# Pacing of row-arrival forwarding in the edge gathers of both GNN layers by a count of issued gathers

A Trainium2 kernel in raw Bass, reviewed for correctness before it was run.

## The reference

~~~python
import numpy as np
import jax
import jax.numpy as jnp
def _softmax(x, axis=-1):
    return jax.nn.softmax(x, axis=axis)
def _gelu(x):
    return jax.nn.gelu(x, approximate=True)
def _silu(x):
    return jax.nn.silu(x)
def _sigmoid(x):
    return jax.nn.sigmoid(x)
def _layernorm(x, axis=-1, eps=1e-05):
    m = jnp.mean(x, axis=axis, keepdims=True)
    v = jnp.var(x, axis=axis, keepdims=True)
    return (x - m) / jnp.sqrt(v + eps)
def _scatter_add(tgt, idx, src, axis=0):
    return tgt.at[idx].add(src)
def _segment_sum(src, seg, n):
    return jax.ops.segment_sum(src, seg, n)
kernel_name = 'mk_gnn_ffn_d1_gnn_r8_4796fd'
def setup_inputs(seed: int=0):
    np.random.seed(seed)
    _w = jnp.asarray
    def _rec_inputs():
        import jax
        import jax.numpy as jnp
        _gk = jax.random.key(seed)
        x = -8.776e-05 + 1 * jax.random.normal(jax.random.fold_in(_gk, 1), (6250, 512), jnp.float32)
        src = jax.random.randint(jax.random.fold_in(_gk, 2), (100000,), 0, 6250, jnp.int32)
        dst = jax.random.randint(jax.random.fold_in(_gk, 3), (100000,), 0, 6250, jnp.int32)
        _o = jnp.argsort(dst, stable=True)
        src = src[_o]
        dst = dst[_o]
        return (x, src, dst)
    x, src, dst = _rec_inputs()
    def _L0_gnn_setup():
        import jax, jax.numpy as jnp
        import numpy as np
        N, E, D = (1250, 20000, 512)
        def _sage_layer(h, src, dst, W_self, W_neigh, b, n_nodes):
            agg = jax.ops.segment_sum(h[src], dst, num_segments=n_nodes)
            deg = jax.ops.segment_sum(jnp.ones_like(dst, dtype=h.dtype), dst, num_segments=n_nodes)
            h_neigh = agg / jnp.maximum(deg, 1.0)[:, None]
            return jax.nn.relu(h @ W_self + h_neigh @ W_neigh + b)
        key = jax.random.key(seed)
        ks = jax.random.split(key, 8)
        scale = 1.0 / np.sqrt(D)
        return {'feats': jax.random.normal(ks[0], (N, D), dtype=jnp.float32), 'src': jax.random.randint(ks[1], (E,), 0, N, dtype=jnp.int32), 'dst': jax.random.randint(ks[2], (E,), 0, N, dtype=jnp.int32), 'W_self1': jax.random.normal(ks[3], (D, D), dtype=jnp.float32) * scale, 'W_neigh1': jax.random.normal(ks[4], (D, D), dtype=jnp.float32) * scale, 'b1': jnp.zeros((D,), dtype=jnp.float32), 'W_self2': jax.random.normal(ks[5], (D, D), dtype=jnp.float32) * scale, 'W_neigh2': jax.random.normal(ks[6], (D, D), dtype=jnp.float32) * scale, 'b2': jnp.zeros((D,), dtype=jnp.float32)}
    _L0_gnn_all = _L0_gnn_setup()
    _L0_gnn_in = {k: v for k, v in _L0_gnn_all.items() if k in ('W_self1', 'W_neigh1', 'b1', 'W_self2', 'W_neigh2', 'b2')}
    del _L0_gnn_all
    def _L0_ffn_setup():
        import jax, jax.numpy as jnp
        import numpy as np
        EPS = 1e-05
        TOP_K = 2
        def _moe_forward(x, Wg, W1, b1, W2, b2, gamma, beta):
            B, S, D = x.shape
            xf = x.reshape(-1, D)
            logits = xf @ Wg
            topv, topi = jax.lax.top_k(logits, TOP_K)
            gate_w = jax.nn.softmax(topv, axis=-1)
            h = jax.nn.relu(jnp.einsum('td,edh->teh', xf, W1) + b1[None])
            y = jnp.einsum('teh,ehd->ted', h, W2) + b2[None]
            mu = jnp.mean(y, axis=-1, keepdims=True)
            var = jnp.mean((y - mu) ** 2, axis=-1, keepdims=True)
            y = (y - mu) / jnp.sqrt(var + EPS) * gamma[None] + beta[None]
            y_sel = jnp.take_along_axis(y, topi[:, :, None], axis=1)
            out = jnp.sum(gate_w[:, :, None] * y_sel, axis=1)
            return out.reshape(B, S, D)
        key = jax.random.key(seed)
        ks = jax.random.split(key, 8)
        B, S, D, H, E = (4, 256, 512, 512, 8)
        sd = lambda fan_in: 1.0 / np.sqrt(fan_in)
        x = jax.random.normal(ks[0], (B, S, D), dtype=jnp.float32)
        Wg = jax.random.uniform(ks[1], (D, E), jnp.float32, -sd(D), sd(D))
        W1 = jax.random.uniform(ks[2], (E, D, H), jnp.float32, -sd(D), sd(D))
        b1 = jax.random.uniform(ks[3], (E, H), jnp.float32, -sd(D), sd(D))
        W2 = jax.random.uniform(ks[4], (E, H, D), jnp.float32, -sd(H), sd(H))
        b2 = jax.random.uniform(ks[5], (E, D), jnp.float32, -sd(H), sd(H))
        gamma = jnp.ones((E, D), jnp.float32)
        beta = jnp.zeros((E, D), jnp.float32)
        return {'x': x, 'Wg': Wg, 'W1': W1, 'b1': b1, 'W2': W2, 'b2': b2, 'gamma': gamma, 'beta': beta}
    _L0_ffn_all = _L0_ffn_setup()
    _L0_ffn_in = {k: v for k, v in _L0_ffn_all.items() if k in ('Wg', 'W1', 'b1', 'W2', 'b2', 'gamma', 'beta')}
    del _L0_ffn_all
    return {'x': x, 'src': src, 'dst': dst, 'L0_gnn_W_self1': _L0_gnn_in['W_self1'], 'L0_gnn_W_neigh1': _L0_gnn_in['W_neigh1'], 'L0_gnn_b1': _L0_gnn_in['b1'], 'L0_gnn_W_self2': _L0_gnn_in['W_self2'], 'L0_gnn_W_neigh2': _L0_gnn_in['W_neigh2'], 'L0_gnn_b2': _L0_gnn_in['b2'], 'L0_ffn_Wg': _L0_ffn_in['Wg'], 'L0_ffn_W1': _L0_ffn_in['W1'], 'L0_ffn_b1': _L0_ffn_in['b1'], 'L0_ffn_W2': _L0_ffn_in['W2'], 'L0_ffn_b2': _L0_ffn_in['b2'], 'L0_ffn_gamma': _L0_ffn_in['gamma'], 'L0_ffn_beta': _L0_ffn_in['beta']}
def reference(x, src, dst, L0_gnn_W_self1, L0_gnn_W_neigh1, L0_gnn_b1, L0_gnn_W_self2, L0_gnn_W_neigh2, L0_gnn_b2, L0_ffn_Wg, L0_ffn_W1, L0_ffn_b1, L0_ffn_W2, L0_ffn_b2, L0_ffn_gamma, L0_ffn_beta):
    import jax
    import jax.numpy as jnp
    def _L0_gnn_ref(feats, src, dst, W_self1, W_neigh1, b1, W_self2, W_neigh2, b2):
        import jax, jax.numpy as jnp
        import numpy as np
        N, E, D = (1250, 20000, 512)
        def _sage_layer(h, src, dst, W_self, W_neigh, b, n_nodes):
            agg = jax.ops.segment_sum(h[src], dst, num_segments=n_nodes)
            deg = jax.ops.segment_sum(jnp.ones_like(dst, dtype=h.dtype), dst, num_segments=n_nodes)
            h_neigh = agg / jnp.maximum(deg, 1.0)[:, None]
            return jax.nn.relu(h @ W_self + h_neigh @ W_neigh + b)
        n_nodes = feats.shape[0]
        h = _sage_layer(feats, src, dst, W_self1, W_neigh1, b1, n_nodes)
        h = _sage_layer(h, src, dst, W_self2, W_neigh2, b2, n_nodes)
        return h
    def _L0_ffn_ref(x, Wg, W1, b1, W2, b2, gamma, beta):
        import jax, jax.numpy as jnp
        import numpy as np
        EPS = 1e-05
        TOP_K = 2
        def _moe_forward(x, Wg, W1, b1, W2, b2, gamma, beta):
            B, S, D = x.shape
            xf = x.reshape(-1, D)
            logits = xf @ Wg
            topv, topi = jax.lax.top_k(logits, TOP_K)
            gate_w = jax.nn.softmax(topv, axis=-1)
            h = jax.nn.relu(jnp.einsum('td,edh->teh', xf, W1) + b1[None])
            y = jnp.einsum('teh,ehd->ted', h, W2) + b2[None]
            mu = jnp.mean(y, axis=-1, keepdims=True)
            var = jnp.mean((y - mu) ** 2, axis=-1, keepdims=True)
            y = (y - mu) / jnp.sqrt(var + EPS) * gamma[None] + beta[None]
            y_sel = jnp.take_along_axis(y, topi[:, :, None], axis=1)
            out = jnp.sum(gate_w[:, :, None] * y_sel, axis=1)
            return out.reshape(B, S, D)
        return _moe_forward(x, Wg, W1, b1, W2, b2, gamma, beta)
    x = x + _L0_gnn_ref(_layernorm(x, axis=-1), src, dst, L0_gnn_W_self1, L0_gnn_W_neigh1, L0_gnn_b1, L0_gnn_W_self2, L0_gnn_W_neigh2, L0_gnn_b2)
    x = x + _L0_ffn_ref(_layernorm(x, axis=-1)[None], L0_ffn_Wg, L0_ffn_W1, L0_ffn_b1, L0_ffn_W2, L0_ffn_b2, L0_ffn_gamma, L0_ffn_beta)[0]
    return x
_drawn_inputs = setup_inputs
def setup_inputs(seed=0):
    import zlib
    import numpy as np
    out = dict(_drawn_inputs(seed))
    spreads = {'L0_gnn_b1': (0.0, 0.1),
     'L0_gnn_b2': (0.0, 0.1),
     'L0_ffn_gamma': (1.0, 0.2),
     'L0_ffn_beta': (0.0, 0.1)}
    factors = {}
    for name, (base, spread) in spreads.items():
        noise = np.random.default_rng([zlib.crc32(name.encode()), seed]).standard_normal(out[name].shape)
        drawn = base * np.exp(spread * noise) if base else spread * noise
        out[name] = jnp.asarray(drawn.astype(out[name].dtype))
    for name, factor in factors.items():
        out[name] = (out[name] * factor).astype(out[name].dtype)
    return out
~~~

## The kernel before

This version passed the check below.

Parts that the change does not touch are left out, as marked.

~~~python
from contextlib import ExitStack
import numpy as np
import concourse.bass as bass
from concourse import mybir
F32 = mybir.dt.float32
F32R = mybir.dt.float32r
I32 = mybir.dt.int32
U32 = mybir.dt.uint32
ALU = mybir.AluOpType
ACT = mybir.ActivationFunctionType
AX = mybir.AxisListType
P = 128
N, D, E = 6250, 512, 100000
NE = 8
KC = D // P
NT = -(-N // P)
LAST = N - P
EPS = 1e-5
PACK = 1024
ST = 17
RING = 6
EB, EP = 7, 112
ET = EB * EP
ETP = ET + ST
FAR = 1.0e6
TT = -(-E // P)
SLOTS = 28
FLY = 14
BATCH = 4
assert SLOTS % FLY == 0 and SLOTS % BATCH == 0
LAG = ST + BATCH - 1
assert LAG % BATCH == 0 and SLOTS > LAG + BATCH
SELW = 3
WHOLE = (2, 5, 8, 11, 14)
NSPLIT = ST - len(WHOLE)
NSEL = -(-ST // SELW)
LN_ROWS = 4
LN_CH = -(-N // (P * LN_ROWS))
LN_BUF = 4
LN_LEFT = N - (LN_CH - 1) * P * LN_ROWS
assert 0 < LN_LEFT <= P
WSPLIT_AT = 6
TE = NT + 1
REGION = TE * P
COLS = NE * TE
DUP = NT * P - N
MID = N // 2
AHEAD = 2
LEAST = 2
YT = 2 * NT + LEAST * NE + 1
TQ = YT + 1
LQ = AHEAD + YT + TE
NB = NE * KC
def start_of(g):
    return min(g * P, LAST)
def build(nc, x, src, dst, w_self1, w_neigh1, b1, w_self2, w_neigh2, b2, Wg, W1, eb1, W2, eb2, gamma, beta, out):
    xn_d = nc.dram_tensor("xn_scratch", (N, D), F32, kind="Internal").ap()
    h1_d = nc.dram_tensor("h1_scratch", (N, D), F32, kind="Internal").ap()
    xn2_d = nc.dram_tensor("xn2_scratch", (N, D), F32, kind="Internal").ap()
    gate_d = nc.dram_tensor("gate_scratch", (N, NE), F32, kind="Internal").ap()
    wsplit_d = nc.dram_tensor("expert_weights_scratch", (NB, P, 2, 2, D), F32, kind="Internal").ap()
    with ExitStack() as ctx:
        def sem(name):
            return ctx.enter_context(nc.semaphore(name))
        def sbc(c, name, shape, dt=F32):
            return c.enter_context(nc.sbuf_tensor(name, shape, dt))
        def sb(name, shape, dt=F32):
            return sbc(ctx, name, shape, dt)
        ident = sb("ident", [P, P])
        upper = sb("upper", [P, P])
        row0 = sb("row0", [P, P])
        onesq = sb("onesq", [P, P])
        iota = sb("iota", [P, P])
        srcT = sb("srcT", [P, ETP], I32)
        dstT = sb("dstT", [P, ETP])
        start_col = sb("start_col", [P, NT + 1])
        iota_g = sb("iota_g", [P, 2, P])
        rdeg = sb("rdeg", [P, NT])
        zero2 = sb("zero2", [2, P], F32R)
        zero_row = sb("zero_row", [2, 2], F32R)
        one2 = sb("one2", [2, P], F32R)
        ones_col = sb("ones_col", [P, 2], F32R)
        eps_col = sb("eps_col", [P, 1])
        rsel = sb("rsel", [2, 2])
        rseli = sb("rseli", [2, 2], I32)
        tab_tile = sb("tab_tile", [1, NT], I32)
        tab_need = sb("tab_need", [1, ET // BATCH], I32)
        tab_extra = sb("tab_extra", [1, NT + 1], I32)
        tab_tiles = sb("tab_tiles", [1, NE + 1], I32)
        tab_end = sb("tab_end", [1, 2], I32)
        tab_use = sb("tab_use", [1, TQ], I32)
        rank0 = sb("rank0", [P, NE, TE])
        iota_c = sb("iota_c", [P, COLS])
        idcode = sb("idcode", [P, NT])
        id_two = sb("id_two", [P, 2, 2], F32R)
        nobody = sb("nobody", [P, NT])
        tri = sb("tri", [P, NE, NE])
        lstq = sb("lstq", [P, LQ], I32)
        validq = sb("validq", [P, LQ])
        b1T = sb("b1T", [P, NE, KC])
        b1_rows = sb("b1_rows", [NB, P])
        wts_all = sb("wts", [P, 4, 2, KC, D], F32R)
        wts = [wts_all[:, 2 * i:2 * i + 2] for i in range(2)]
        wts_e = wts_all[:].rearrange("p a h k n -> p (a h k n)").rearrange(
            "p (r k h m n) -> p r k h m n", r=2, k=KC, h=2, m=2)
        store_all = sb("store_all", [P, 32, D])
        rows, w_raw = store_all[:, 0:SLOTS], store_all[:, 24:32].rearrange("p (m k) n -> p m k n", m=2)
        raw_blocks = store_all[:, SLOTS:SLOTS + 2]
        bias_all = sb("bias", [2, 2, D], F32R)
        bias = [bias_all[:, i, :] for i in range(2)]
# ... lines 111 to 219 left out
            m_gs = sbc(c3, "m_gs", [P, 1])
            idx_x = sbc(c3, "idx_x", [P, 1], I32)
            idx_g = sbc(c3, "idx_g", [P, 1], I32)
            idx_s = sbc(c3, "idx_s", [P, 1], I32)
            nrow = sbc(c3, "nrow", [P, NE])
            valid = sbc(c3, "valid", [P, NE, TE])
            ntile = sbc(c3, "ntile", [P, NE])
            t_tri = sbc(c3, "t_tri", [P, NE, NE])
            tcum = sbc(c3, "tcum", [P, NE])
            t_cmp = sbc(c3, "t_cmp", [1, TQ, NE])
            t_e = sbc(c3, "t_e", [1, TQ])
            lst_d = sbc(c3, "lst_d", [P, NE, TE])
            lst_0 = sbc(c3, "lst_0", [P, NE])
            lall = sbc(c3, "lall", [P, NE, TE + 1])
            lst_v = sbc(c3, "lst_v", [P, NE, TE])
            lst = sbc(c3, "lst", [P, NE, TE], I32)
            gap = sbc(c3, "gap", [P, NT])
            gexp = sbc(c3, "gexp", [P, NT])
            gsum = sbc(c3, "gsum", [P, NT])
            g0 = sbc(c3, "g0", [P, NT])
            g1 = sbc(c3, "g1", [P, NT])
            gm = sbc(c3, "gm", [P, NT, NE])
            gm1 = sbc(c3, "gm1", [P, NT, NE])
        ps = ctx.enter_context(nc.psum_tensor("ps", [P, 8, 512], F32))
        aT_p, sT_p, dense_p, xT_p = (ps[:, i, :] for i in range(2, 6))
        lg_p, pre_p, lst_p = ps[:, 6, 0:NE], ps[:, 6, P:P + 2 * NE], ps[:, 7, 0:COLS]
        other_p, spare_p = ps[:, 6, 2 * P:2 * P + NE], ps[:, 7, COLS:COLS + 2 * NE].rearrange("p (e j) -> p e j", j=2)
        def agg_of(g):
            return ps[:, g % 2, :] if isinstance(g, int) else \
                ps[:, bass.ds(g % 2, 1), :].rearrange("p a d -> p (a d)")
        def deg_of(g):
            return ps[:, 6 + g % 2, 0:2] if isinstance(g, int) else \
                ps[:, bass.ds(g % 2 + 6, 1), 0:2].rearrange("p a d -> p (a d)")
        mxT_p, mh_p, mhT_p, my_p = (ps[:, i, :] for i in range(4))
        s_const = sem("s_const")
        s_constv = sem("s_constv")
        s_ln_in = [sem(f"s_ln_in{i}") for i in range(LN_BUF)]
        s_ln_st = sem("s_ln_st")
        s_ln_mv = sem("s_ln_mv")
        s_ln_std = sem("s_ln_std")
        s_ln_r = sem("s_ln_r")
        s_ln_b = sem("s_ln_b")
        s_ln_out = sem("s_ln_out")
        s_xn = [sem(f"s_xn{i}") for i in range(LN_BUF)]
        s_edges = sem("s_edges")
        s_tab = sem("s_tab")
        s_tabT = sem("s_tabT")
        s_raw = sem("s_raw")
        s_brow = sem("s_brow")
        s_wset = sem("s_wset")
        s_wg = sem("s_wg")
        s_b1P = sem("s_b1P")
        s_wraw = sem("s_wraw")
        s_wh = sem("s_wh")
        s_wl = sem("s_wl")
        s_wst = sem("s_wst")
        s_expert = [sem(f"s_expert{i}") for i in range(2)]
        s_whi = sem("s_whi")
        s_wlo = sem("s_wlo")
        s_bstep = sem("s_bstep")
        s_passed = sem("s_passed")
        s_gate = sem("s_gate")
        s_gate_st = sem("s_gate_st")
        s_pick = sem("s_pick")
        s_lst = sem("s_lst")
        names = ("iota sel arr slot hi lo seg hix lox segx node rdeg0 rdeg evac aggT aggHi aggLo self selfT selfHi "
                 "selfLo selfUsed dense res store xt bst mv std rstd nmr xn2 xT xTc logit lg mx ix e01 mask pref "
                 "run prod pos posi rowi rowf colf oh listed xst").split()
        L = [{n: sem(f"s{l + 1}_{n}") for n in names if (n[:4] != "rdeg" if l else n not in
              ("xt bst mv std rstd nmr xn2 xT xTc logit lg mx ix e01 mask pref run prod pos "
               "posi rowi rowf colf oh listed xst").split())} for l in range(2)]
        s_rows = [sem(f"s_rows{k}") for k in range(FLY)]
        s_cnt = sem("s_cnt")
        M = {n: sem(f"m_{n}") for n in ("x xT xHi xLo h hc hT hr hHi hLo y yb bst mv std r rg b norm gam out "
                                        "g gs idx idxg idxs scat").split()}
        CONST, CONSTV = 25, 24
        SPARE = 6
        TAB_DONE = 36
        NEED_DONE = 34
        EXPERT = 16 * (KC + 3)
        GATED = 9
        CNT_DONE = 11
        block = ctx.enter_context(nc.Block())
        def value(eng, cell, top):
            return eng.value_load(cell, min_val=0, max_val=top)
        def all_tiles(eng):
            return eng.value_load(tab_tiles[0:1, NE:NE + 1], min_val=2 * NT, max_val=YT - 2)
        def last_but_one(eng):
            return eng.value_load(tab_end[0:1, 0:1], min_val=2 * NT - 2, max_val=YT - 4)
        def weights_hi(act, n, par):
            act.wait_ge(s_raw, n * 32 + 32)
            for m in range(2):
                act.activation(wts[par][:, m, 0], w_raw[:, m], ACT.Copy).then_inc(s_whi, 1)
        def weights_lo(dve, n, par):
            for m in range(2):
                dve.wait_ge(s_whi, n * 2 + m + 1)
                dve.tensor_tensor(wts[par][:, m, 1], w_raw[:, m], wts[par][:, m, 0].bitcast(F32),
                                  ALU.subtract).then_inc(s_wlo, 1)
        def ln_part(t, c):
            return t[:, :] if c < LN_CH - 1 else t[0:LN_LEFT, 0:1]
        def ln_rows(c):
            return range(LN_ROWS if c < LN_CH - 1 else 1)
        def all_xn(eng):
            for i in range(LN_BUF):
                eng.wait_ge(s_xn[i], 16 * len(range(i, LN_CH, LN_BUF)))
        def biases(dve):
            dve.wait_ge(s_brow, 32)
            dve.tensor_copy(bias_all[:], bias_raw[:]).then_inc(s_bstep, 1)
            dve.wait_ge(s_bstep, 1)
            dve.tensor_scalar(bias_t[:], bias_all[:].bitcast(F32), rsel[:, 1:2], None, ALU.mult).then_inc(s_bstep, 1)
            dve.tensor_scalar(bias_raw[:], bias_raw[:], rsel[:, 0:1], None, ALU.mult).then_inc(s_bstep, 1)
            dve.wait_ge(s_bstep, 3)
            dve.tensor_tensor(bias_all[:], bias_t[:], bias_raw[:], ALU.add).then_inc(s_bstep, 1)
            dve.wait_ge(s_bstep, 4)
        def weights_ready(dve, n):
            dve.wait_ge(s_wlo, n * 2 + 2)
            dve.sem_inc(s_wset, 1)
        def alone(eng, semaphore, v):
            eng.wait_ge(semaphore, v)
            eng.sem_inc(s_passed, 1)
        def within(v, top):
            return v if isinstance(v, int) else v.with_bounds(min_val=0, max_val=top)
        def layer(eng, step, hooks, table, opening=None, tail=None, loop_end=None, early=None, lead=0, last=0):
            back = max([d for fs in hooks.values() for _, d in fs] + [2 if early else 0])
            def tile(g, more={}):
                def cell(t, i):
                    return t[0:1, i:i + 1] if isinstance(g, int) else t[0:1, bass.ds(i, 1)]
                packed = value(eng, cell(table, g), ET * PACK + ET)
                t0, n = within(packed // PACK, ET), within(packed % PACK, ET)
                if opening:
                    opening(g, t0)
                for k in range(ST + 1):
                    for f, d in hooks.get(k, []):
                        if not isinstance(g, int) or g >= max(d, 0):
                            f(g - d)
                    for f in more.get(k, []):
                        f(g - (back + 1))
                    if k < ST:
                        step(k, g, None, t0 + k)
                with eng.If_lt(eng.to_reg(0), eng.to_reg(n)):
                    x0 = value(eng, cell(tab_extra, g), NT * ET)
                    with eng.Fori(0, n) as j:
                        step(ST, g, x0 + j, within(t0 + ST + j, ETP - 1))
                    if loop_end:
                        loop_end(x0 + n)
# ... lines 365 to 376 left out
                for k in sorted(hooks):
                    for f, d in hooks[k]:
                        if g - d < NT:
                            f(g - d)
        def ring(k):
            return k % RING if k < ST else RING - 1
        def split_no(k):
            return k - len([w for w in WHOLE if w < k])
        def free_at(g, k):
            if k == ST:
                return g * ST + (ST // RING * RING + RING)
            if k >= RING:
                return g * ST + (k + 1)
            return g * ST + (RING + min(k - (ST % RING - 1), 0))
        def slot_of(t):
            return rows[:, bass.ds(t % SLOTS, 1), :].rearrange("p a d -> p (a d)")
        def own_rows(n):
            return slice(DUP, P) if isinstance(n, int) and n == NT - 1 else slice(0, P)
        def rows_at(t, n):
            return t[start_of(n):start_of(n) + P, :] if isinstance(n, int) else t[bass.ds(n * P, P), :]
        @block.sync
        def _(sp):
            def chunk_of(t, c):
                r0 = c * P * LN_ROWS
                return t[r0:r0 + P * LN_ROWS, :].rearrange("(p j) d -> p j d", p=P) if c < LN_CH - 1 else \
                    t[r0:N, :].rearrange("(p j) d -> p j d", j=1)
            def load_chunk(c):
                sp.dma_start(ln_part(ln_in[c % LN_BUF], c), chunk_of(x, c)).then_inc(s_ln_in[c % LN_BUF], 16)
            def store_chunk(c):
                sp.wait_ge(s_ln_out, c + 1)
                sp.dma_start(chunk_of(xn_d, c), ln_part(ln_out[c % LN_BUF], c)).then_inc(s_xn[c % LN_BUF], 16)
            def load_set(n, wa, wb):
                if not (isinstance(n, int) and n == 0):
                    sp.wait_ge(s_wset, n)
                sp.dma_start(w_raw[:, 0], wa.rearrange("(k p) n -> p k n", p=P)).then_inc(s_raw, 16)
                sp.dma_start(w_raw[:, 1], wb.rearrange("(k p) n -> p k n", p=P)).then_inc(s_raw, 16)
            load_chunk(0)
            sp.wait_ge(s_const, 2)
            full = (EB - 1) * EP * P
            tail_rows = (E - full) // P
            for j, lst in enumerate((src, dst)):
                sp.dma_start(ed_i[:, j, 0:EB - 1, :],
                             lst[0:full].rearrange("(b p e) -> p b e", p=EP, e=P)).then_inc(s_edges, 16)
                sp.dma_start(ed_i[0:tail_rows, j, EB - 1, :],
                             lst[full:full + tail_rows * P].rearrange("(p e) -> p e", e=P)).then_inc(s_edges, 16)
                sp.dma_start(ed_i[tail_rows:tail_rows + 1, j, EB - 1, 0:E - full - tail_rows * P],
                             lst[full + tail_rows * P:E].rearrange("(a e) -> a e", a=1)).then_inc(s_edges, 16)
            load_chunk(1)
            load_chunk(2)
            load_chunk(3)
            sp.dma_start(wg_s[:], Wg.rearrange("(k p) e -> p k e", p=P)).then_inc(s_wg, 16)
            sp.dma_start(b1_rows[:], eb1.rearrange("e (k p) -> (e k) p", p=P)).then_inc(s_wg, 16)
            brow = lambda b: b.rearrange("(a n) -> a n", a=1)
            for c in range(LN_CH):
                store_chunk(c)
                if c + LN_BUF < LN_CH:
                    load_chunk(c + LN_BUF)
                if c == 2:
                    load_set(0, w_neigh1, w_self1)
                    for i, b in enumerate((b1, b2)):
                        sp.dma_start(bias_raw[:, i], brow(b).to_broadcast([2, D])).then_inc(s_brow, 16)
            load_set(1, w_neigh2, w_self2)
            def load_expert(e, par):
                for k in range(KC):
                    sp.dma_start(wts_e[:, par, k].bitcast(F32), wsplit_d[e * KC + k] if isinstance(e, int) else
                                 wsplit_d[bass.ds(e * KC + k, 1)].rearrange("a p h m n -> (a p) h m n")) \
                        .then_inc(s_expert[par], 16)
            def load_rows_of(e, par):
                at = (lambda t: t[e:e + 1]) if isinstance(e, int) else (lambda t: t[bass.ds(e, 1)])
                for i, d in enumerate((eb2, gamma, beta)):
                    sp.dma_start(gbb[:, par, i], at(d).to_broadcast([P, D])).then_inc(s_expert[par], 16)
            def arrived(l, b, j):
                sp.wait_ge(s_rows[j % FLY], (b * (SLOTS // FLY) + j // FLY + 1) * 16 + l * 16 * len(range(j % FLY, TT, FLY)))
                sp.sem_inc(L[l]["arr"], 1)
            def freed(l, b, j):
                S = L[l]
                m = b * (SLOTS // BATCH) + (j - LAG) // BATCH
                packed = value(sp, tab_need[0:1, m:m + 1] if isinstance(m, int) else
                               tab_need[0:1, bass.ds(within(m, ET // BATCH - 1), 1)], NT * (ST + 1) * PACK)
                sp.wait_ge(S["seg"], packed // PACK + RING)
                sp.wait_ge(S["segx"], packed % PACK + 1)
                sp.sem_inc(S["slot"], BATCH)
            def forward(l, b, j):
                arrived(l, b, j)
                if j % BATCH == 0 and (not isinstance(b, int) or b * SLOTS + j >= LAG):
                    freed(l, b, j)
            for l in range(2):
                if l == 1:
                    sp.wait_ge(L[0]["store"], 16 * NT)
                    sp.wait_ge(s_wst, 32 * NB + 1)
                    load_expert(0, 0)
                if l == 0:
                    sp.wait_ge(s_tab, TAB_DONE)
                for j in range(SLOTS):
                    forward(l, 0, j)
                with sp.Fori(1, TT // SLOTS) as b:
                    for j in range(SLOTS):
                        forward(l, b, j)
                for j in range(TT % SLOTS):
                    forward(l, TT // SLOTS, j)
                sp.sem_inc(L[l]["arr"], ETP - TT)
            sp.wait_ge(L[1]["dense"], NT)
            load_expert(1, 1)
            sp.wait_ge(L[1]["lo"], NT * NSPLIT)
            sp.wait_ge(s_cnt, 2)
            load_rows_of(0, 0)
            load_rows_of(1, 1)
            sp.wait_ge(s_expert[0], EXPERT)
            sp.sem_inc(s_wset, 1)
            sp.wait_ge(s_gate, GATED)
            sp.dma_start(gate_d[0:LAST + DUP, :].rearrange("(n p) e -> p n e", p=P), gm[:, 0:NT - 1, :]) \
                .then_inc(s_gate_st, 16)
            sp.dma_start(gate_d[LAST + DUP:N, :], gm[DUP:P, NT - 1, :]).then_inc(s_gate_st, 16)
            sp.wait_ge(s_expert[1], EXPERT)
            sp.sem_inc(s_wset, 1)
            sp.wait_ge(s_cnt, CNT_DONE)
            with sp.Fori(1, NE // 2) as e2:
                for par in range(2):
                    e = e2 * 2 + par
                    q = value(sp, tab_tiles[0:1, bass.ds(within(e - 1, NE), 1)], YT - 1)
                    alone(sp, M["y"], q + 1)
                    alone(sp, M["out"], q + 1)
                    load_expert(e, par)
                    load_rows_of(e, par)
                    alone(sp, s_expert[par], e2 * EXPERT + EXPERT)
                    sp.sem_inc(s_wset, 1)
        @block.gpsimd
        def _(pool):
            k = [0]
            def did(ins, wait=False):
                k[0] += 1
                ins.then_inc(s_const, 1)
                if wait:
                    pool.wait_ge(s_const, k[0])
            did(pool.memset(ed_i[:, 1, EB - 1, :], int(FAR)))
            did(pool.memset(ed_i[:, 0, EB - 1, :], 0))
            did(pool.iota(iota_i[:], pattern=[[1, P]], base=0, channel_multiplier=0))
            did(pool.iota(thr_i[:], pattern=[[P, NT]], base=0, channel_multiplier=0))
            did(pool.iota(tid_i[:], pattern=[[EP, EB]], base=0, channel_multiplier=1))
            did(pool.iota(rseli[:], pattern=[[1, 2]], base=0, channel_multiplier=1))
            did(pool.memset(eps_col[:], EPS))
            did(pool.memset(zero2[:].bitcast(F32), 0.0))
            did(pool.memset(one2[:].bitcast(F32), 1.0))
            did(pool.memset(ones_col[:].bitcast(F32), 1.0))
            did(pool.memset(onesq[:], 1.0))
            did(pool.memset(row0[:], 0.0), wait=True)
            did(pool.memset(row0[0:1, :], 1.0))
            did(pool.memset(ident[:], 0.0), wait=True)
            did(pool.affine_select(out=ident[:], in_=ident[:], compare_op=ALU.not_equal, fill=1.0, base=0,
                                   pattern=[[-1, P]], channel_multiplier=1))
            did(pool.memset(upper[:], 1.0), wait=True)
            did(pool.affine_select(out=upper[:], in_=upper[:], compare_op=ALU.is_ge, fill=0.0, base=-1,
                                   pattern=[[1, P]], channel_multiplier=-1))
            did(pool.memset(srcT[:, ET:ETP], 0))
            did(pool.memset(dstT[:, ET:ETP], FAR))
            did(pool.memset(zero_row[:].bitcast(F32), 0.0))
            did(pool.iota(rank_i[:], pattern=[[0, NE], [P, TE]], base=0, channel_multiplier=1))
            did(pool.iota(col_i[:], pattern=[[P, COLS]], base=0, channel_multiplier=0))
            did(pool.iota(part_i[:], pattern=[[0, 1]], base=0, channel_multiplier=1))
            did(pool.iota(ecol_i[:], pattern=[[0, NE], [1, NE]], base=0, channel_multiplier=0))
            did(pool.iota(erow_i[:], pattern=[[1, NE], [0, NE]], base=0, channel_multiplier=0))
            assert k[0] == CONST
            pool.wait_ge(s_tab, TAB_DONE)
            all_xn(pool)
            pool.iota(ebase_i[:], pattern=[[REGION, NE]], base=0, channel_multiplier=0).then_inc(s_const, 1)
            pool.iota(tq_i[:], pattern=[[1, TQ]], base=0, channel_multiplier=0).then_inc(s_const, 1)
            for l, rows_d in ((0, xn_d), (1, h1_d)):
                S = L[l]
                if l == 1:
                    pool.wait_ge(L[0]["store"], 16 * NT)
                for t in range(TT):
                    if l == 0 and t == 24:
                        pool.wait_ge(s_wset, 2)
                    if t >= SLOTS and t % BATCH == 0:
                        pool.wait_ge(S["slot"], t - SLOTS + BATCH)
                    elif t >= FLY - BATCH and t % BATCH == 0:
                        pool.wait_ge(S["arr"], t - FLY + BATCH)
                    pool.indirect_dma_start(
                        rows[:, t % SLOTS, :], None, rows_d,
                        bass.IndirectOffsetOnAxis(ap=srcT[:, t:t + 1], axis=0)).then_inc(s_rows[t % FLY], 16)
            def column(q):
                return lstq[:, q + AHEAD:q + AHEAD + 1] if isinstance(q, int) else lstq[:, bass.ds(q + AHEAD, 1)]
            def next_rows(q):
                if not (isinstance(q, int) and q == 0):
                    alone(pool, M["x"], 16 * q)
                pool.tensor_copy(idx_x[:], column(q)).then_inc(M["idx"], 1)
            def next_gates(q):
                if not (isinstance(q, int) and q == 0):
                    alone(pool, M["g"], 16 * q)
                pool.tensor_copy(idx_g[:], column(q)).then_inc(M["idxg"], 1)
            def next_places(q):
                if not (isinstance(q, int) and q == 0):
                    alone(pool, M["scat"], 16 * q)
                pool.tensor_copy(idx_s[:], column(q)).then_inc(M["idxs"], 1)
            def gather_x(q):
                if not (isinstance(q, int) and q == 0):
                    alone(pool, M["xT"], q)
                alone(pool, M["idx"], q + 1)
                pool.indirect_dma_start(m_x, None, xn2_d,
                                        bass.IndirectOffsetOnAxis(ap=idx_x[:, 0:1], axis=0)).then_inc(M["x"], 16)
            def gather_gates(q):
                if not (isinstance(q, int) and q == 0):
                    alone(pool, M["gs"], q)
                alone(pool, M["idxg"], q + 1)
                pool.indirect_dma_start(m_g[:], None, gate_d,
                                        bass.IndirectOffsetOnAxis(ap=idx_g[:, 0:1], axis=0)).then_inc(M["g"], 16)
            def scatter(q):
                alone(pool, M["idxs"], q + 1)
                alone(pool, M["out"], q + 2)
                pool.indirect_dma_start(out, bass.IndirectOffsetOnAxis(ap=idx_s[:, 0:1], axis=0), m_y, None,
                                        compute_op=ALU.add).then_inc(M["scat"], 16)
            def tile_m(q, loads=True):
                if loads:
                    gather_x(q + 2)
                if not isinstance(q, int) or q >= 1:
                    gather_gates(q - 1)
                if not isinstance(q, int) or q >= 2:
                    next_places(q - 2)
                    scatter(q - 2)
                if loads:
                    next_rows(q + 3)
                next_gates(q)
            pool.wait_ge(L[1]["store"], 16 * NT)
            pool.wait_ge(L[1]["xst"], 16 * NT)
            pool.wait_ge(s_cnt, CNT_DONE)
            pool.wait_ge(s_lst, 2 * NE)
            qT = all_tiles(pool)
            next_rows(0)
            gather_x(0)
            next_rows(1)
            gather_x(1)
            next_rows(2)
            pool.wait_ge(s_gate_st, 32)
            for q in range(3):
                tile_m(q)
            with pool.Fori(3, qT) as q:
                tile_m(q)
            qe = last_but_one(pool)
            gather_gates(qe + 1)
            for i in range(2):
                next_places(qe + i)
                scatter(qe + i)
            alone(pool, M["scat"], 16 * (qe + 2))
            alone(pool, M["x"], 16 * (qe + 4))
        @block.scalar
        def _(act):
            act.wait_ge(s_const, CONST)
            def ln_sqrt(c):
                act.wait_ge(s_ln_mv, c + 1)
                pj = ln_part(ln_mv[c % 2], c)
                act.activation(ln_std[c % 2][0:pj.shape[0], 0:pj.shape[1]], pj[:, :, 1], ACT.Sqrt,
                               bias=eps_col[0:pj.shape[0], 0:1], scale=1.0).then_inc(s_ln_std, 1)
# ... lines 629 to 647 left out
            for l in range(2):
                S = L[l]
# ... lines 650 to 657 left out
                if l == 0:
                    act.sem_inc(s_wst, 1)
                def half(k, g, x, t):
                    if k in WHOLE:
# ... lines 662 to 807 left out
        def _(dve):
# ... lines 809 to 868 left out
            def tables():
                dve.wait_ge(s_edges, 96)
                t(dve.tensor_copy(ed_f[:, 0], ed_i[:, 0]), wait=False)
                t(dve.tensor_copy(ed_f[:, 1], ed_i[:, 1]))
                t(dve.tensor_reduce(out=t_max[:], in_=ed_f[:, 1], axis=AX.X, op=ALU.max), wait=False)
                t(dve.tensor_reduce(out=t_min[:], in_=ed_f[:, 1], axis=AX.X, op=ALU.min))
                over_g = lambda a: a.unsqueeze(1).to_broadcast([EP, NT, EB])
                over_b = lambda a: a[0:EP, :].unsqueeze(2).to_broadcast([EP, NT, EB])
                t(dve.tensor_tensor(cmp_m[:], over_g(t_max[:]), over_b(thr_lo[:]), ALU.is_lt))
                t(dve.scalar_tensor_tensor(out=cmp_v[:], in0=cmp_m[:], scalar=float(ET), in1=over_g(tid[:]),
                                           op0=ALU.mult, op1=ALU.max))
                t(dve.tensor_reduce(out=first_c[:], in_=cmp_v[:], axis=AX.X, op=ALU.min))
                t(dve.tensor_tensor(cmp_m[:], over_g(t_min[:]), over_b(thr_hi[:]), ALU.is_lt))
                t(dve.tensor_tensor(cmp_v[:], cmp_m[:], over_g(tid[:]), ALU.mult))
                t(dve.tensor_tensor(cmp_v[:], cmp_v[:], cmp_m[:], ALU.add))
                t(dve.tensor_reduce(out=end_c[:], in_=cmp_v[:], axis=AX.X, op=ALU.max))
            def tables2():
                dve.wait_ge(s_tabT, 1)
                t(dve.tensor_reduce(out=first_g[:], in_=ps[0:NT, 4, 0:EP], axis=AX.X, op=ALU.min), wait=False)
                t(dve.tensor_reduce(out=end_g[:], in_=ps[0:NT, 4, P:P + EP], axis=AX.X, op=ALU.max))
                t(dve.tensor_tensor(span_g[:], end_g[:], first_g[:], ALU.subtract))
                t(dve.tensor_scalar(n_g2[:], span_g[:], -float(ST), 0.0, ALU.add, ALU.max))
# ... lines 891 to 893 left out
                for j in range(2):
                    dstl = srcT if j == 0 else dstT
                    t(dve.tensor_copy(dstl[:, 0:4 * EP], ps[:, 2 * j, 0:4 * EP]), wait=False)
                    t(dve.tensor_copy(dstl[:, 4 * EP:ET], ps[:, 2 * j + 1, 0:3 * EP]), wait=False)
# ... lines 898 to 915 left out
                t(dve.scalar_tensor_tensor(out=in_win[:], in0=ahead[:], scalar=0.0, in1=in_win[:],
                                           op0=ALU.is_ge, op1=ALU.mult))
                t(dve.tensor_reduce(out=need[:], in_=in_win[:].rearrange("p g b -> p b g"), axis=AX.X, op=ALU.max))
            def tables3():
                dve.wait_ge(s_tabT, 4)
# ... lines 921 to 941 left out
            dve.wait_ge(s_tab, TAB_DONE)
            dve.sem_inc(s_wl, 1)
            for l in range(2):
                S = L[l]
# ... lines 946 to 949 left out
                else:
# ... lines 951 to 957 left out
                    dve.wait_ge(s_constv, CONSTV + 3)
                dve.sem_inc(S["lox"], 1)
                def of_tile(g):
                    return iota_g[:, g % 2, :] if isinstance(g, int) else \
# ... lines 962 to 1081 left out
                def positions(n):
                    dve.wait_ge(S["prod"], n + 1)
                    dve.tensor_reduce(out=place[:], in_=prod[:], axis=AX.X, op=ALU.add).then_inc(S["pos"], 1)
                def whole(n):
                    dve.wait_ge(S["pos"], n + 1)
# ... lines 1087 to 1136 left out
            cstep(dve.tensor_tensor(gap[:], top2[:, 1, :], top2[:, 0, :], ALU.subtract))
            dve.sem_inc(s_gate, 1)
            cstep(dve.tensor_tensor(nrow[:], run[:], ebase[:], ALU.subtract))
            cstep(dve.tensor_tensor(valid[:], rank0[:], over_t(nrow[:]), ALU.is_lt))
            cstep(dve.tensor_reduce(out=ntile[:], in_=valid[0:P], axis=AX.X, op=ALU.add))
            cstep(dve.tensor_scalar(ntile[:], ntile[:], float(LEAST), None, ALU.max))
            cstep(dve.tensor_tensor(t_tri[:], tri[:], over_e(ntile[:]), ALU.mult))
            cstep(dve.tensor_reduce(out=tcum[:], in_=t_tri[:], axis=AX.X, op=ALU.add))
            dve.tensor_copy(tab_tiles[:, 1:NE + 1], tcum[0:1, :])
            cstep(dve.tensor_scalar(tab_end[:, 0:1], tcum[0:1, NE - 1:NE], -2.0, None, ALU.add))
            cstep(dve.tensor_tensor(t_cmp[:], tq[:].unsqueeze(2).to_broadcast([1, TQ, NE]), over_q(tcum[0:1, :]),
                                    ALU.is_ge))
            cstep(dve.tensor_reduce(out=t_e[:], in_=t_cmp[:], axis=AX.X, op=ALU.add))
            dve.tensor_scalar(tab_use[:, 0:1], t_e[:, 0:1], float(PACK), None, ALU.mult)
            cstep(dve.scalar_tensor_tensor(out=tab_use[:, 1:TQ], in0=t_e[:, 1:TQ], scalar=float(PACK),
# ... lines 1152 to 1186 left out
            assert kg[0] == GATED - 1
            dve.sem_inc(s_gate, 1)
            def x_lo(q):
                dve.wait_ge(M["xHi"], q + 1)
# ... lines 1191 to 1233 left out
            def expert_before(q):
                cell = tab_use[0:1, q:q + 1] if isinstance(q, int) else tab_use[0:1, bass.ds(q, 1)]
                return within(value(dve, cell, (PACK + 1) * NE) % PACK, NE - 1)
            dve.sem_inc(M["out"], 1)
            qT = all_tiles(dve)
            x_lo(0)
# ... lines 1240 to 1273 left out
        def _(pe):
# ... lines 1275 to 1306 left out
            for l in range(2):
                S = L[l]
                pe.sem_inc(S["seg"], RING)
                pe.sem_inc(S["segx"], 1)
                def opening(g, t0):
                    if not (isinstance(g, int) and g < 2):
# ... lines 1313 to 1437 left out
            pe.wait_ge(s_cnt, CNT_DONE)
            pe.sem_inc(M["y"], 1)
            qT = all_tiles(pe)
            x_t_m(0)
# ... lines 1442 to 1458 left out
_INS = ['x', 'src', 'dst', 'L0_gnn_W_self1', 'L0_gnn_W_neigh1', 'L0_gnn_b1', 'L0_gnn_W_self2', 'L0_gnn_W_neigh2',
        'L0_gnn_b2', 'L0_ffn_Wg', 'L0_ffn_W1', 'L0_ffn_b1', 'L0_ffn_W2', 'L0_ffn_b2', 'L0_ffn_gamma', 'L0_ffn_beta']
def kernel(**inputs):
# ... lines 1462 to 1465 left out
    for name in _INS:
        a = np.ascontiguousarray(inputs[name])
        arrays[f"in_{name}"] = a
        args.append(nc.dram_tensor(f"in_{name}", a.shape, mybir.dt.from_np(a.dtype), kind="ExternalInput").ap())
    args.append(nc.dram_tensor("out_0", (N, D), F32, kind="ExternalOutput").ap())
# ... lines 1471 to 1474 left out
~~~

## The change

The Pool queue issues 782 indirect row gathers per layer, and the sync engine forwards each landing to the compute engines through `arr`. The change adds a semaphore `s_tick` that Pool raises once per gather through `engine_sem`. Sync now forwards gather t only after gather t + `PACE` has been issued, while still waiting for the gather's own completion on `s_rows`. At the end of each layer Pool adds `PACE` so that the last forwards are released.

~~~diff
--- before.py
+++ after.py
@@ -30,8 +30,9 @@
 assert SLOTS % FLY == 0 and SLOTS % BATCH == 0
 LAG = ST + BATCH - 1
 assert LAG % BATCH == 0 and SLOTS > LAG + BATCH
 SELW = 3
+PACE = 4
 WHOLE = (2, 5, 8, 11, 14)
 NSPLIT = ST - len(WHOLE)
 NSEL = -(-ST // SELW)
 LN_ROWS = 4
@@ -288,8 +289,9 @@
         L = [{n: sem(f"s{l + 1}_{n}") for n in names if (n[:4] != "rdeg" if l else n not in
               ("xt bst mv std rstd nmr xn2 xT xTc logit lg mx ix e01 mask pref run prod pos "
                "posi rowi rowf colf oh listed xst").split())} for l in range(2)]
         s_rows = [sem(f"s_rows{k}") for k in range(FLY)]
+        s_tick = sem("s_tick")
         s_cnt = sem("s_cnt")
         M = {n: sem(f"m_{n}") for n in ("x xT xHi xLo h hc hT hr hHi hLo y yb bst mv std r rg b norm gam out "
                                         "g gs idx idxg idxs scat").split()}
         CONST, CONSTV = 25, 24
@@ -445,8 +447,9 @@
                 at = (lambda t: t[e:e + 1]) if isinstance(e, int) else (lambda t: t[bass.ds(e, 1)])
                 for i, d in enumerate((eb2, gamma, beta)):
                     sp.dma_start(gbb[:, par, i], at(d).to_broadcast([P, D])).then_inc(s_expert[par], 16)
             def arrived(l, b, j):
+                sp.wait_ge(s_tick, b * SLOTS + j + PACE + 1 + l * (TT + PACE))
                 sp.wait_ge(s_rows[j % FLY], (b * (SLOTS // FLY) + j // FLY + 1) * 16 + l * 16 * len(range(j % FLY, TT, FLY)))
                 sp.sem_inc(L[l]["arr"], 1)
             def freed(l, b, j):
                 S = L[l]
@@ -552,9 +555,11 @@
                     elif t >= FLY - BATCH and t % BATCH == 0:
                         pool.wait_ge(S["arr"], t - FLY + BATCH)
                     pool.indirect_dma_start(
                         rows[:, t % SLOTS, :], None, rows_d,
-                        bass.IndirectOffsetOnAxis(ap=srcT[:, t:t + 1], axis=0)).then_inc(s_rows[t % FLY], 16)
+                        bass.IndirectOffsetOnAxis(ap=srcT[:, t:t + 1], axis=0),
+                        engine_sem=s_tick).then_inc(s_rows[t % FLY], 16)
+                pool.sem_inc(s_tick, PACE)
             def column(q):
                 return lstq[:, q + AHEAD:q + AHEAD + 1] if isinstance(q, int) else lstq[:, bass.ds(q + AHEAD, 1)]
             def next_rows(q):
                 if not (isinstance(q, int) and q == 0):
~~~

## The check

The check is the build for the chip, then a run in the instruction-level simulator with its race detector on. The run must end, and the outputs must be finite and agree with the reference within bounds. The ways it can end:

A. it passes
B. a data race: two accesses to the same memory (SBUF, PSUM or DRAM) that nothing orders, a PSUM bank conflict among them
C. a semaphore race: a wait that different increments can meet, or an increment or clear that is not ordered with a wait and can change what the wait sees
D. deadlock or hang: instructions wait on each other for ever, whether the build finds the cycle, the simulator stops, or the run times out
E. NaN or inf turns up in an output or on the way
F. wrong values: finite, but they differ from the reference by more than the check allows
G. a read of memory that was never written or still holds another tile's data, or an access out of bounds
H. the build refuses the kernel: no space, an operand or instruction that the hardware rules do not allow, or a check of the builder such as low-precision accumulation
I. the chip stops the program with an error

## The review, before the run

**Row data.** The gathers write `rows[:, t % SLOTS, :]`, and readers follow `arr`. The full wait on `s_rows[j % FLY]` still stands before `sp.sem_inc(L[l]["arr"], 1)`. The new wait only delays `arr`, so no reader moves earlier and no slot is freed earlier. A tick that came too soon could not expose stale rows. In-flight gathers per `s_rows` semaphore cannot grow. Once t ≥ 28, the slot wait at t implies that forward(t-8) ran, so at most t-7..t+3 are open: 11, against `FLY` = 14.

**Counts.** TT = ceil(100000/128) = 782. Forward t of layer 0 waits for t + 5. The last, t = 781, waits for 786, and Pool supplies 782 + 4 = 786. Layer 1 adds `l * (TT + PACE)` = 786, so its first wait is 791 and its last 1572, which is exactly the total. The loop gives b = 1..26 and the tail uses b = 27, j = 0..25, so `b * SLOTS + j` reaches 781. The totals assume `engine_sem` adds 1 per gather. A larger step would only loosen the pacing.

**Cycle between sync and Pool, early trips.** At t = 12 Pool waits for `arr` ≥ 2. Forward(1) needs tick 6, and 12 gathers are issued. At t = 24 it waits for `arr` ≥ 14. Forward(13) needs 18, and 24 are issued.

**Cycle, steady state.** At t ≥ 28 Pool waits for `slot` ≥ t - 24, which forward(t-8) provides. That needs tick t - 3, and t gathers are issued. Conversely, gather t+4 depends on a forward no later than t-4, which sync has already passed. `freed` runs at the same `arr` level as before, since sync is sequential. The windows PE must finish for `seg` and `segx` are therefore covered as before.

**The stop at t = 24.** Pool holds there until `s_wset` reaches 2. By the gathers issued, sync could formerly forward through index 23; now it stops at index 20, with `arr` = 20. This is safe if the second weight set is ready before anything needs row 20. `load_set(1, ...)` is issued before the forwards, and the first tile's normal 17-row window needs only `arr` = 17. The exact place of `weights_ready` for that set lies in omitted code.

**Layer boundary.** Pool's layer-1 gathers wait for `L[0]["store"]`. Those stores depend on layer 0's forwards, so layer-1 ticks cannot help a layer-0 wait.

**Semaphore ordering, the place of least trust.** `pool.sem_inc(s_tick, PACE)` follows gathers whose ticks Pool has not waited for. The Trainium skill's PSUM page says semaphore instructions run on the sequencer, which waits for dispatch and not completion of earlier engine work. The +4 could therefore land before the last few ticks, and a wait such as 780 could be met by a different set of increments. The effect on data is nil, because `s_rows` remains. A detector that separates sequencer from engine increments could still object. Elsewhere, `weights_ready` waits for `s_wlo` before its `sem_inc`. If increments from one queue count as ordered, the pattern is clean. The ordinary ticks come from one in-order issuer, as the `s_const` increments do.

**Build.** The visible semaphores, counted from their declarations, rise from 154 to 155. The wait uses a register expression of the same kind as the `s_rows` one. Two waits before one `sem_inc` already appear in `freed`. `engine_sem` is a builder argument with no other use in the visible code, so its acceptance is assumed.

**Other points.** Shapes, index columns, dtypes and arithmetic are untouched. No uninitialised read is added.

The bookkeeping closes exactly, and the added wait is redundant for data safety. The remaining doubts are the unordered final increment, the omitted weight setup and the builder argument.

Chances: A 64%, B 2%, C 16%, D 9%, E 1%, F 1%, G 1%, H 5%, I 1%.

Forecast: A

## The result

The version failed with a semaphore race.

~~~text
SemaphoreRace: Pool (I-4221) increments semaphore 226:s_tick from 782 to 786 and is not ordered after SP (I-726)'s wait for it >= 778, which can be met by Pool (I-4207) (incremented it to 778) and also by this update: on hardware the wait may pass after either.
~~~

## The repair

A later version passed the same check. Against the failing version:

~~~diff
--- before.py
+++ after.py
@@ -442,19 +442,20 @@
                 for k in range(KC):
                     sp.dma_start(wts_e[:, par, k].bitcast(F32), wsplit_d[e * KC + k] if isinstance(e, int) else
                                  wsplit_d[bass.ds(e * KC + k, 1)].rearrange("a p h m n -> (a p) h m n")) \
                         .then_inc(s_expert[par], 16)
             def load_rows_of(e, par):
                 at = (lambda t: t[e:e + 1]) if isinstance(e, int) else (lambda t: t[bass.ds(e, 1)])
                 for i, d in enumerate((eb2, gamma, beta)):
                     sp.dma_start(gbb[:, par, i], at(d).to_broadcast([P, D])).then_inc(s_expert[par], 16)
             def arrived(l, b, j):
-                sp.wait_ge(s_tick, b * SLOTS + j + PACE + 1 + l * (TT + PACE))
+                if not isinstance(b, int) or b * SLOTS + j + PACE < TT:
+                    alone(sp, s_tick, b * SLOTS + (j + PACE + 1 + l * TT))
                 sp.wait_ge(s_rows[j % FLY], (b * (SLOTS // FLY) + j // FLY + 1) * 16 + l * 16 * len(range(j % FLY, TT, FLY)))
                 sp.sem_inc(L[l]["arr"], 1)
             def freed(l, b, j):
                 S = L[l]
                 m = b * (SLOTS // BATCH) + (j - LAG) // BATCH
                 packed = value(sp, tab_need[0:1, m:m + 1] if isinstance(m, int) else
                                tab_need[0:1, bass.ds(within(m, ET // BATCH - 1), 1)], NT * (ST + 1) * PACK)
                 sp.wait_ge(S["seg"], packed // PACK + RING)
                 sp.wait_ge(S["segx"], packed % PACK + 1)
@@ -552,19 +553,18 @@
                         pool.wait_ge(s_wset, 2)
                     if t >= SLOTS and t % BATCH == 0:
                         pool.wait_ge(S["slot"], t - SLOTS + BATCH)
                     elif t >= FLY - BATCH and t % BATCH == 0:
                         pool.wait_ge(S["arr"], t - FLY + BATCH)
                     pool.indirect_dma_start(
                         rows[:, t % SLOTS, :], None, rows_d,
                         bass.IndirectOffsetOnAxis(ap=srcT[:, t:t + 1], axis=0),
                         engine_sem=s_tick).then_inc(s_rows[t % FLY], 16)
-                pool.sem_inc(s_tick, PACE)
             def column(q):
                 return lstq[:, q + AHEAD:q + AHEAD + 1] if isinstance(q, int) else lstq[:, bass.ds(q + AHEAD, 1)]
             def next_rows(q):
                 if not (isinstance(q, int) and q == 0):
                     alone(pool, M["x"], 16 * q)
                 pool.tensor_copy(idx_x[:], column(q)).then_inc(M["idx"], 1)
             def next_gates(q):
                 if not (isinstance(q, int) and q == 0):
                     alone(pool, M["g"], 16 * q)
~~~

## Which parts matter

Each of these was run through the same check:

- only the part of the repair at lines 451 to 451 (from `sp.wait_ge(s_tick, b * SLOTS + j + PACE + 1 + l * (TT + PACE))`) of the failing version: failed with a semaphore race, as before
- only the part of the repair at lines 561 to 561 (from `pool.sem_inc(s_tick, PACE)`) of the failing version: deadlocked ("DeadlockException: Deadlock detected! / simulate(): machine quiescent with 11 timeline(s) still parked — deadlock: /   core 0 I-16060: parked on DeviceAcquire { device: Engine { engine: PE, component: WAIT_STAGE }, role: OTHER, parts: DeviceParts { mask: 65535, mode: 0 } }")

## Why

The fault is `pool.sem_inc(s_tick, PACE)`, which gives `s_tick` a second kind of increment while sync may still be waiting for the first kind.

Each gather raises `s_tick` through `engine_sem=s_tick`. The message's "from 782 to 786" confirms one tick per gather, since TT = 782 and `PACE` is 4. The update it names is therefore the closing increment of layer 0.

Sync's `arrived` for row t in layer 0 waits for t + 5, so the wait for 778 belongs to t = 773. That is b = 27, j = 17, in the unrolled tail. Its own tick comes from gather 777, which brings the count to 778.

The number 778 follows from what Pool last waited for:

- Pool's last wait in the gather loop stands before gather 780: `slot` ≥ 780 − 28 + 4 = 756.
- `freed` first runs at index 20 and adds 4 every fourth index. The value 756 is its 189th addition, at index 20 + 4·188 = 772.
- Sync adds it after `arrived` for row 772, whose wait was for 777.

Pool therefore knows that every wait up to 777 has passed, and nothing after that. The waits for 778 to 782, for rows 773 to 777, are not ordered before the closing increment. The first of them is the one reported.

The closing increment is a sequencer instruction, while the name `engine_sem` suggests that a gather's tick comes from engine work. Pool has no wait on `s_tick` itself before it adds 4. With only the known 777 ticks landed, the extra 4 would make 781, and the waits for 778 to 781 would pass before their own gathers had ticked.

The repair has two parts, and the runs show that both are needed.

Deleting `pool.sem_inc(s_tick, PACE)` removes the second source. Alone it deadlocked. By the code, sync in the layer 0 tail reaches the wait for 783 at row 778, and layer 0 supplies only 782 ticks. The next tick belongs to a layer 1 gather, which stands after `pool.wait_ge(L[0]["store"], 16 * NT)`. Those stores need the last rows to be forwarded, so sync waits for Pool and Pool waits for the stores behind sync. The printed text names only a parked PE instruction, so this chain is read from the code.

The change in `arrived` skips the tick wait where `b * SLOTS + j + PACE < TT` is false, that is for rows 778 to 781. It also drops the extra `PACE` from the layer 1 offset. Alone it still raced: the jump from 782 to 786 remained, and so did the waits for 778 to 782.

Together they cure the fault rather than silence it. Only gather ticks feed `s_tick`, the largest layer 0 wait is 782, and layer 1's ticks come after layer 0's stores. The last four rows rely on `s_rows` alone, as every row did in the version before the change.

Two things are not settled. Replacing `sp.wait_ge` by `alone(sp, ...)` was never separated from the guard and the offset, so whether a plain wait would pass is not run. It is also not shown why the checker accepts later gather ticks that are equally unordered after a wait. The repaired version passed with them, so being later and unordered is not by itself what it rejects.

## On a chip

On a chip a few waits near the end of a layer could pass early, which would only loosen the pacing: by the code the full `s_rows` wait still guards every row, and no count falls short. That sequencer increments can overtake unfinished engine work rests on the Trainium skill's PSUM page; no chip run is shown.

## The review in hindsight

The review named the right line as the place of least trust and gave the right mechanism, including "a wait such as 780 could be met by a different set of increments". It still chose A and gave C 16%.

The step that went wrong is "If increments from one queue count as ordered, the pattern is clean." That was left as an assumption, although the same paragraph had cited the skill page for the opposite. The precedent, `weights_ready`, points the other way: there `dve.wait_ge(s_wlo, n * 2 + 2)` stands before the `sem_inc`, and Pool has no such wait on `s_tick`.

"The effect on data is nil, because `s_rows` remains" is sound for values. A semaphore race, though, is judged by whether a wait can be met by different increments, not by whether data is harmed.

One more count would have shown which waits were exposed. The review had derived that `slot` at t is provided by forward(t−8). Applied to Pool's last wait, at t = 780, this gives forward 772 and a wait for 777. The waits from 778 to 782 then plainly have nothing between them and the closing increment.

The totals, the early and steady-state cycle checks and the layer boundary were right.

## What to carry to other kernels

When a change adds a closing bulk increment to a counter that another engine waits on step by step, find the incrementing engine's last wait and list the consumer waits not yet known to have passed. If any of them can be met by both the ordinary increments and the bulk one, the check may report a semaphore race, as it did here, even when another semaphore guards the data. Where another semaphore still guards the data in full, as `s_rows` does here, skipping the final waits is a way out, but remove the bulk increment and adjust the waits and offsets together: here one half alone raced and the other half alone deadlocked.
